# A change to a kernel

A Trainium2 kernel in Tile for eight cores. Each change is traced through the code before it is run; then its result is given, and at the end why.

## The inputs

From the reference program:

~~~python
kernel_name = 'mk_seq_postln_d1_jaxref_r4_756a73'
~~~

The reference program's inputs, by name, type and shape, before any split over the cores:

~~~text
L0_attn_batch: bfloat16 [16, 1024, 256]
L0_attn_W_qkv: bfloat16 [256, 768]
L0_attn_u_qkv: bfloat16 [768]
L0_attn_sigma_qkv: bfloat16 [1]
L0_attn_W_proj: bfloat16 [256, 256]
L0_attn_u_proj: bfloat16 [256]
L0_attn_sigma_proj: bfloat16 [1]
L0_ffn_weight_fp8: bfloat16 [256, 256]
L0_ffn_bias: bfloat16 [256]
L0_ffn_input_scale: bfloat16 [1]
L0_ffn_weight_scale: bfloat16 [1]
~~~

## The kernel

This version passes the check below.

~~~python
import numpy as np
import concourse.bass as bass
from concourse.kernels.custom_comms.mesh import tile_mesh_allgather_device
from concourse import mybir
from concourse.libnrt import PhysicalAddress, get_dma_mask_from_physical, logical_to_physical_core_id
F32 = mybir.dt.float32
BF16 = mybir.dt.bfloat16
I32 = mybir.dt.int32
ALU = mybir.AluOpType
ACTF = mybir.ActivationFunctionType
P = 128
D = 256
HEADS = 16
SEQ = 1024
NB = 2
NT = SEQ // P
EPS = 1e-5
CHUNKS = [(0, 0, 4), (1, 0, 4), (0, 4, 4), (1, 4, 2), (1, 6, 1), (1, 7, 1)]
CAPS = (1, 2, 2)
PEW = "pe"
PELAT = 1.2
DVE_AHEAD = 0.9
def input_shard_spec():
    return {"L0_attn_batch": (("core_a", "core_b", "hbm"), None, None)}
def super_units(heads, qt0, nqt):
    units = []
    m = 2 if nqt == 4 else 4
    for i in range(0, len(heads), m):
        some = heads[i:i + m]
        full = [(h, kt, qt0 + j) for h in some for kt in range(qt0) for j in range(nqt)]
        rows = [[(h, qt0 + j, qt0 + q) for q in range(j, nqt)] for j in range(nqt) for h in some]
        if nqt == 4:
            rows = rows[0:2] + [rows[2] + rows[6], rows[3] + rows[7], rows[4] + rows[5]]
        stream = [blk for row in rows for blk in row] + full
        assert len(stream) % 4 == 0
        for c in range(0, len(stream), 4):
            segs = []
            for h, kt, qt in stream[c:c + 4]:
                if segs and segs[-1][0] == h and segs[-1][1] == kt and segs[-1][2] + segs[-1][3] == qt:
                    segs[-1][3] += 1
                else:
                    segs.append([h, kt, qt, 1])
            units.append(segs)
    return units
def kernel(tc, ins, outs):
    nc = tc.nc
    x = ins["L0_attn_batch"]
    out = outs[0]
    par_np = np.zeros((P, 8), np.float32)
    for p in range(P):
        par_np[p, p // 16] = 1.0
    par_d = nc.inline_tensor(par_np, name="par_c")
    import contextlib
    with contextlib.ExitStack() as st:
        cpool = st.enter_context(tc.tile_pool(name="const", bufs=1))
        work = st.enter_context(tc.tile_pool(name="work", bufs=2))
        ppool = st.enter_context(tc.tile_pool(name="pp", bufs=9))
        spsum = st.enter_context(tc.tile_pool(name="spsum", bufs=1, space=bass.MemoryType.PSUM))
        mpsum = st.enter_context(tc.tile_pool(name="mpsum", bufs=3, space=bass.MemoryType.PSUM))
        xs = cpool.tile([P, NB * NT, D], BF16, name="xs")
        ident = cpool.tile([P, P], BF16, name="ident")
        par = cpool.tile([P, 8], F32, name="par")
        wqkv = cpool.tile([P, 2, 3 * D], BF16, name="wqkv")
        uq = cpool.tile([1, 3 * D], BF16, name="uq")
        wp = cpool.tile([P, 2, D], BF16, name="wp")
        up = cpool.tile([P, D], BF16, name="up")
        wf = cpool.tile([P, 2, D], BF16, name="wf")
        bias = cpool.tile([P, D], BF16, name="bias")
        scal = cpool.tile([P, 4], BF16, name="scal")
        xsrc = x.rearrange("b (t p) d -> p (b t) d", p=P)
        wsrc = ins["L0_attn_W_qkv"].rearrange("(c p) d -> p c d", p=P)
        nc.scalar.dma_start(out=uq[:], in_=ins["L0_attn_u_qkv"][:].unsqueeze(0))
        nc.sync.dma_start(out=wqkv[:, 0, :], in_=wsrc[:, 0, :])
        nc.scalar.dma_start(out=wqkv[:, 1, :], in_=wsrc[:, 1, :])
        nc.sync.dma_start(out=xs[:, 0:4, :], in_=xsrc[:, 0:4, :])
        nc.sync.dma_start(out=par[:], in_=par_d[:, :])
        nc.sync.dma_start(out=scal[:, 0:1], in_=ins["L0_attn_sigma_qkv"][:].partition_broadcast(P))
        nc.gpsimd.memset(ident[:], 1.0)
        nc.gpsimd.affine_select(out=ident[:], in_=ident[:], pattern=[[1, P]], compare_op=ALU.is_equal, fill=0.0,
                                base=0, channel_multiplier=-1)
        warm = cpool.tile([P, 1], F32, name="warm")
        nc.vector.memset(warm[:], 0.0)
        nc.scalar.activation(warm[:], warm[:], ACTF.Exp)
        ones = cpool.tile([P, P], F32, name="ones")
        nc.vector.memset(ones[:], 1.0)
        nc.sync.dma_start(out=xs[:, 8:12, :], in_=xsrc[:, 8:12, :])
        nc.sync.dma_start(out=wp[:], in_=ins["L0_attn_W_proj"].rearrange("(c p) d -> p c d", p=P))
        nc.sync.dma_start(out=up[:], in_=ins["L0_attn_u_proj"][:].partition_broadcast(P))
        nc.sync.dma_start(out=scal[:, 1:2], in_=ins["L0_attn_sigma_proj"][:].partition_broadcast(P))
        nc.sync.dma_start(out=scal[:, 2:3], in_=ins["L0_ffn_input_scale"][:].partition_broadcast(P))
        nc.sync.dma_start(out=scal[:, 3:4], in_=ins["L0_ffn_weight_scale"][:].partition_broadcast(P))
        nc.sync.dma_start(out=wf[:], in_=ins["L0_ffn_weight_fp8"].rearrange("(c p) d -> p c d", p=P))
        nc.sync.dma_start(out=bias[:], in_=ins["L0_ffn_bias"][:].partition_broadcast(P))
        nc.sync.dma_start(out=xs[:, 4:8, :], in_=xsrc[:, 4:8, :])
        nc.sync.dma_start(out=xs[:, 12:16, :], in_=xsrc[:, 12:16, :])
        kT = cpool.tile([P, 8, 2, NB * SEQ], BF16, name="kT")
        flags = cpool.tile([P, 8, 1], F32, name="flags")
        recs = cpool.tile([P, NB * NT * HEADS], F32, name="recs")
        rec_pos = [0]
        zero = cpool.tile([P, 512], BF16, name="zero")
        nc.gpsimd.memset(zero[:], 0.0)
        kTz = kT[:].rearrange("p a g t -> p (a g) t")
        def clear_k(blk):
            kz = kT[:, :, 1, 0:512] if blk == 0 else kTz[:, :, blk * 512:(blk + 1) * 512]
            nc.sync.dma_start(out=kz, in_=zero[:].unsqueeze(1).to_broadcast([P, 8 if blk == 0 else 16, 512]))
        ones_b = cpool.tile([1, P], BF16, name="ones_b")
        nc.vector.memset(ones_b[:], 1.0)
        half = cpool.tile([P, 4], F32, name="half")
        nc.gpsimd.memset(half[:], 0.5)
        mhalf = cpool.tile([P, 4], F32, name="mhalf")
        nc.gpsimd.memset(mhalf[:], -0.5)
        xT = cpool.tile([P, 2, NB * SEQ], BF16, name="xT")
        qT = cpool.tile([P, 2, NB * SEQ], BF16, name="qT")
        v17 = cpool.tile([P, NB * NT, HEADS, 17], BF16, name="v17")
        nc.gpsimd.memset(v17[:, :, :, 16:17], 1.0)
        osb = cpool.tile([P, NB * NT, D], BF16, name="osb")
        every = [nc.dram_tensor(f"every{ci}", [P, 7, c[2], D], BF16) for ci, c in enumerate(CHUNKS)]
        def sigma(w, u, ncols, nm, pool, tag, act):
            wu = cpool.tile([P, 2], F32, name=f"wu_{nm}")
            for c in range(2):
                junk = work.tile([P, 3 * D], BF16, tag="junk", name="junk")
                nc.vector.scalar_tensor_tensor(
                    out=junk[:, :ncols], in0=w[:, c, :], scalar=1.0, in1=u,
                    op0=ALU.mult, op1=ALU.mult, accum_out=wu[:, c:c + 1])
            wub = cpool.tile([P, 2], BF16, name=f"wub_{nm}")
            nc.vector.tensor_copy(wub[:], wu[:])
            yield 0.2, 1.2, True
            nch = ncols // P
            ps = pool.tile([P, 512], F32, tag=tag, name="sig_ps")
            for j in range(nch):
                for c in range(2):
                    nc.tensor.matmul(ps[:, j:j + 1], lhsT=w[:, c, j * P:(j + 1) * P], rhs=wub[:, c:c + 1],
                                     start=(c == 0), stop=(c == 1))
            yield PEW
            sq = cpool.tile([P, 2], F32, name=f"sq_{nm}")
            rsb = cpool.tile([P, 8], F32, name=f"rsb_{nm}")
            nc.vector.scalar_tensor_tensor(
                out=rsb[:, 6:8], in0=wub[:], scalar=1.0, in1=wub[:],
                op0=ALU.mult, op1=ALU.mult, accum_out=sq[:, 1:2])
            if act:
                nc.scalar.activation(rsb[:, :nch], ps[:, :nch], ACTF.Square, accum_out=sq[:, 0:1])
            else:
                nc.vector.tensor_copy(rsb[:, :nch], ps[:, :nch])
                nc.vector.scalar_tensor_tensor(
                    out=rsb[:, :nch], in0=rsb[:, :nch], scalar=1.0, in1=rsb[:, :nch],
                    op0=ALU.mult, op1=ALU.mult, accum_out=sq[:, 0:1])
            yield 0.2, 0.5, True
            tot = pool.tile([P, 512], F32, tag=tag, name="sig_tot")
            nc.tensor.matmul(tot[:, 0:2], lhsT=ones[:], rhs=sq[:], start=True, stop=True)
            yield PEW
            r = cpool.tile([P, 1], F32, name=f"r_{nm}")
            nc.vector.reciprocal(r[:], tot[:, 0:1])
            if act:
                nc.vector.scalar_tensor_tensor(out=qsc[:], in0=tot[:, 1:2], scalar=sig2[:], in1=r[:], op0=ALU.mult, op1=ALU.mult)
            ratio = cpool.tile([P, 1], F32, name=f"ratio_{nm}")
            nc.vector.tensor_tensor(ratio[:], tot[:, 1:2], r[:], op=ALU.mult)
            rat[nm] = ratio
            yield 0.2, 0.4
        rat = {}
        def k_mm(blk, g, pool, tag):
            tok = slice(blk * 512, (blk + 1) * 512)
            kp = pool.tile([P, 512], F32, tag=tag, name="k_ps")
            for h in range(2):
                nc.tensor.matmul(kp[:], lhsT=wqkv[:, h, D + g * P:D + (g + 1) * P], rhs=xT[:, h, tok],
                                 start=(h == 0), stop=(h == 1))
            kf = work.tile([P, 512], BF16, tag="kf", name="kf", bufs=3)
            return kp, kf
        def k_mask(blk, g, kf, which):
            tok = slice(blk * 512, (blk + 1) * 512)
            for a in which:
                nc.vector.tensor_scalar(kT[:, a, g, tok], kf[:], par[:, a:a + 1], None, op0=ALU.mult)
        def q_mm(blk, g, pool, tag):
            tok = slice(blk * 512, (blk + 1) * 512)
            qp = pool.tile([P, 512], F32, tag=tag, name="q_ps")
            for h in range(2):
                nc.tensor.matmul(qp[:], lhsT=wqkv[:, h, g * P:(g + 1) * P], rhs=xT[:, h, tok],
                                 start=(h == 0), stop=(h == 1))
            return qp
        def q_ev(blk, g, qp):
            tok = slice(blk * 512, (blk + 1) * 512)
            nc.vector.tensor_scalar(qT[:, g, tok], qp[:], qsc[:], None, op0=ALU.mult)
        def v_part(blk, tt, pool, tag, act):
            t0 = blk * 4
            vp = pool.tile([P, 2, D], F32, tag=tag, name="v_ps")
            for t in range(2):
                a = (t0 + tt * 2 + t) * P
                for h in range(2):
                    nc.tensor.matmul(vp[:, t, :], lhsT=xT[:, h, a:a + P], rhs=wqkv[:, h, 2 * D:3 * D],
                                     start=(h == 0), stop=(h == 1))
            yield PEW
            o, i = (v17[:, t0 + tt * 2:t0 + tt * 2 + 2, :, 0:16], vp[:].rearrange("p t (h e) -> p t h e", h=HEADS))
            if act:
                nc.scalar.activation(o, i, ACTF.Copy)
            else:
                nc.vector.tensor_copy(o, i)
            yield 0.2, 0.7, True
        def kq_gen(blk, g):
            kp, kf = k_mm(blk, g, mpsum, "m")
            yield PEW
            nc.vector.tensor_copy(kf[:], kp[:])
            tok = slice(blk * 512, (blk + 1) * 512)
            for a in range(8):
                nc.sync.dma_start(out=kT[16 * a:16 * a + 16, a, g, tok], in_=kf[16 * a:16 * a + 16, :])
            yield 0.2, 0.66, True
            qp = q_mm(blk, g, mpsum, "m")
            yield PEW
            q_ev(blk, g, qp)
            yield 0.2, 0.66, True
        def qkv_gen(blk):
            t0 = blk * 4
            tok = slice(blk * 512, (blk + 1) * 512)
            tp = mpsum.tile([P, 2, 512], BF16, tag="m", name="xt_ps")
            for h in range(2):
                for t in range(4):
                    nc.tensor.transpose(tp[:, h, t * P:(t + 1) * P], xs[:, t0 + t, h * P:(h + 1) * P], ident[:])
            yield PEW
            for h in range(2):
                nc.vector.tensor_copy(xT[:, h, tok], tp[:, h, :])
            yield 0.2, 1.2, True
            for g in range(2):
                yield from kq_gen(blk, g)
            if blk == 2:
                clear_k(1)
                clear_k(3)
            for tt in range(2):
                yield from v_part(blk, tt, mpsum, "m", False)
        M_ALL = {mybir.EngineType.PE, mybir.EngineType.Activation, mybir.EngineType.DVE, mybir.EngineType.SP}
        order = st.enter_context(tc.manual_schedule(engines=M_ALL))
        clear_k(0)
        clear_k(2)
        ub = spsum.tile([P, 2, 512], F32, tag="s2", name="ub")
        ub = ub[:].rearrange("p c w -> p (c w)")[:, 0:3 * D]
        for c in range(0, 3 * D, 512):
            w = min(512, 3 * D - c)
            nc.tensor.matmul(ub[:, c:c + w], lhsT=ones_b[:], rhs=uq[:, c:c + w], start=True, stop=True)
        xt_a = spsum.tile([P, 2, 512], F32, tag="s1", name="xt_a")
        xt_b = spsum.tile([P, 1, 512], F32, tag="s0", name="xt_b")
        sg = sigma(wqkv, ub, 3 * D, "qkv", mpsum, "m", True)
        next(sg)
        for h, tpp in enumerate((xt_a, xt_b)):
            tv = tpp[:, 0, :].bitcast(BF16)
            for t in range(4):
                nc.tensor.transpose(tv[:, t * P:(t + 1) * P], xs[:, t, h * P:(h + 1) * P], ident[:])
            if h == 0:
                nc.vector.tensor_copy(xT[:, h, 0:512], tv[:, 0:512])
            else:
                nc.scalar.activation(xT[:, h, 0:512], tv[:, 0:512], ACTF.Copy)
        kp0, kf0 = k_mm(0, 0, mpsum, "m")
        nc.scalar.activation(kf0[:], kp0[:], ACTF.Copy)
        next(sg)
        next(sg)
        qp0 = xt_a[:, 1, :]
        for h in range(2):
            nc.tensor.matmul(qp0, lhsT=wqkv[:, h, 0:P], rhs=xT[:, h, 0:512], start=(h == 0), stop=(h == 1))
        k_mask(0, 0, kf0, (0, 1))
        sig2 = cpool.tile([P, 1], F32, name="sig2")
        qsc = cpool.tile([P, 1], F32, name="qsc")
        nc.gpsimd.tensor_tensor(sig2[:], scal[:, 0:1], scal[:, 0:1], op=ALU.mult)
        nc.gpsimd.tensor_scalar(sig2[:], sig2[:], 0.25, None, op0=ALU.mult)
        next(sg)
        next(sg)
        nc.vector.tensor_scalar(qT[:, 0, 0:512], qp0, qsc[:], None, op0=ALU.mult)
        k_mask(0, 0, kf0, (2, 3, 4, 5, 6, 7))
        for _ in v_part(0, 0, mpsum, "m", False):
            pass
        def rest0():
            yield from kq_gen(0, 1)
        s12 = cpool.tile([P, 1], F32, name="s12")
        sc_f = cpool.tile([P, 4], F32, name="sc_f")
        inv_is = cpool.tile([P, 1], F32, name="inv_is")
        eps2 = cpool.tile([P, 1], F32, name="eps2")
        is2 = cpool.tile([P, 1], F32, name="is2")
        eis2 = cpool.tile([P, 1], F32, name="eis2")
        tail = [False]
        bias_z = cpool.tile([P, D], F32, name="bias_z")
        wfT = cpool.tile([P, 2, D], BF16, name="wfT")
        fsc = sc_f[:, 3:4]
        def prep():
            yield from sigma(wp, up[:], D, "proj", mpsum, "m", False)
            nc.vector.tensor_copy(sc_f[:], scal[:])
            r12 = cpool.tile([P, 1], F32, name="r12")
            root = cpool.tile([P, 1], F32, name="root12")
            nc.vector.tensor_tensor(r12[:], rat["qkv"][:], rat["proj"][:], op=ALU.mult)
            nc.gpsimd.tensor_tensor(root[:], r12[:], half[:, 0:1], op=ALU.pow)
            yield 1.8, 0.3
            nc.vector.scalar_tensor_tensor(out=s12[:], in0=root[:], scalar=sc_f[:, 0:1], in1=sc_f[:, 1:2], op0=ALU.mult, op1=ALU.mult)
            ais = cpool.tile([P, 1], F32, name="ais")
            nc.vector.scalar_tensor_tensor(out=ais[:], in0=sc_f[:, 2:3], scalar=-1.0, in1=sc_f[:, 2:3], op0=ALU.mult, op1=ALU.max)
            nc.vector.reciprocal(inv_is[:], ais[:])
            nc.vector.tensor_tensor(is2[:], ais[:], ais[:], op=ALU.mult)
            nc.vector.tensor_scalar(eis2[:], is2[:], EPS, None, op0=ALU.mult)
            nc.vector.scalar_tensor_tensor(out=eps2[:], in0=inv_is[:], scalar=EPS, in1=inv_is[:], op0=ALU.mult, op1=ALU.mult)
            nc.vector.tensor_scalar(bias_z[:], bias[:], inv_is[:], None, op0=ALU.mult)
            yield 0.2, 1.0, True
            wft_ps = mpsum.tile([P, 2, D], BF16, tag="m", name="wft_ps")
            for i in range(2):
                for o in range(2):
                    nc.tensor.transpose(wft_ps[:, i, o * P:(o + 1) * P], wf[:, o, i * P:(i + 1) * P], ident[:])
            yield PEW
            nc.vector.tensor_copy(wfT[:], wft_ps[:])
            yield 0.2, 0.4
        class Chunk:
            pass
        def make_chunk(ci, b, qt0, nqt):
            ch = Chunk()
            ch.ci, ch.b, ch.qt0, ch.nqt = ci, b, qt0, nqt
            ch.attn = work.tile([P, 4, D], BF16, tag="attn", name="attn")
            hgs = [(0, 0), (0, 1), (1, 0), (1, 1)]
            per = {1: 4, 2: 2, 3: 2, 4: 1}[nqt]
            ch.supers = [hgs[i:i + per] for i in range(0, 4, per)]
            ch.units = []
            ch.avt = {}
            ch.left = {}
            for si, sup in enumerate(ch.supers):
                heads = [(g, a) for (g, sh) in sup for a in range(4 * sh, 4 * sh + 4)]
                us = super_units(heads, qt0, nqt)
                ch.units += [(si, u) for u in us]
                ch.left[si] = len(us)
            return ch
        class Ent:
            pass
        class Grp:
            pass
        def emit_qk(G):
            ch = G.ch
            G.s_ps = spsum.tile([P, G.cap, 512], F32, tag="s%d" % G.slot, name="s_ps")
            for i, (si, segs) in enumerate(G.us):
                c0 = 0
                for ((g, a), kt, qlo, nq) in segs:
                    ktok = ch.b * SEQ + kt * P
                    qtok = ch.b * SEQ + qlo * P
                    nc.tensor.matmul(G.s_ps[:, i, c0:c0 + nq * P], lhsT=kT[:, a, g, ktok:ktok + P],
                                     rhs=qT[:, g, qtok:qtok + nq * P], start=True, stop=True)
                    c0 += nq * P
        def emit_exp(G):
            n = len(G.us)
            p_sb = ppool.tile([P, 2, 512], BF16, tag="p", name="p_sb")
            G.p_sb = p_sb
            nc.scalar.activation(p_sb[:, 0:n, :], G.s_ps[:, 0:n, :], ACTF.Exp)
            pos = []
            for i, (si, segs) in enumerate(G.us):
                c0 = 4 * i
                for (h, kt, qlo, nq) in segs:
                    if kt == qlo:
                        pos.append(c0)
                    c0 += nq
            pv = p_sb[:].rearrange("p c (j w) -> p (c j) w", w=P)
            while pos:
                n = 1
                if len(pos) > 1:
                    d = pos[1] - pos[0]
                    while n < len(pos) and pos[n] - pos[n - 1] == d:
                        n += 1
                v = pv[:, pos[0]:pos[n - 1] + 1:d, :] if n > 1 else pv[:, pos[0]:pos[0] + 1, :]
                nc.gpsimd.affine_select(out=v, in_=v, pattern=[[0, n], [1, P]],
                                        compare_op=ALU.is_ge, fill=0.0, base=0, channel_multiplier=-1)
                pos = pos[n:]
        def emit_av(G):
            ch = G.ch
            nqt, qt0, b = ch.nqt, ch.qt0, ch.b
            attn_v = ch.attn[:].rearrange("p t (g s x e) -> p t g s x e", g=2, s=2, x=4)
            done = 0.0
            for i, (si, segs) in enumerate(G.us):
                first = si not in ch.avt
                if first:
                    ch.avt[si] = mpsum.tile([P, nqt, len(ch.supers[si]), 4, 17], F32, tag="m", name="av_ps")
                av = ch.avt[si]
                ch.left[si] -= 1
                c0 = 0
                for bi, ((g, a), kt, qlo, nq) in enumerate(segs):
                    gi = ch.supers[si].index((g, a // 4))
                    for j in range(nq):
                        last = ch.left[si] == 0 and bi == len(segs) - 1 and j == nq - 1
                        nc.tensor.matmul(
                            av[:, qlo + j - qt0, gi, a % 4, :], lhsT=G.p_sb[:, i, c0:c0 + P],
                            rhs=v17[:, b * NT + kt, 8 * g + a, :],
                            start=first, stop=last, skip_group_check=True)
                        first = False
                        c0 += P
                if ch.left[si] == 0:
                    ng = len(ch.supers[si])
                    n0 = rec_pos[0]
                    rec_pos[0] += nqt * ng * 4
                    rec = recs[:, n0:n0 + nqt * ng * 4]
                    rv = rec.rearrange("p (t g r) -> p t g r", t=nqt, g=ng)
                    if ng == 4:
                        nc.vector.reciprocal(rv[:, 0], av[:, 0, :, :, 16])
                        nc.vector.tensor_tensor(
                            ch.attn[:, 0, :].rearrange("p (x e) -> p x e", e=16),
                            av[:, 0, :, :, 0:16].rearrange("p g x e -> p (g x) e"),
                            rec.unsqueeze(2).to_broadcast([P, 16, 16]), op=ALU.mult)
                        return 0.6
                    for gj, (gg, ss) in enumerate(ch.supers[si]):
                        nc.vector.reciprocal(rv[:, :, gj, :], av[:, :, gj, :, 16])
                        nc.vector.tensor_tensor(
                            attn_v[:, 0:nqt, gg, ss, :, :], av[:, :, gj, :, 0:16],
                            rv[:, :, gj, :].unsqueeze(3).to_broadcast([P, nqt, 4, 16]), op=ALU.mult)
                        done += 0.2 + 0.09 * nqt
            return done
        def post(ci, b, qt0, nqt, attn, exch=True):
            t0 = b * NT + qt0
            aT_ps = mpsum.tile([P, 2, 512], BF16, tag="m", name="aT_ps")
            for h in range(2):
                for t in range(nqt):
                    nc.tensor.transpose(aT_ps[:, h, t * P:(t + 1) * P], attn[:, t, h * P:(h + 1) * P], ident[:])
            aT = work.tile([P, 2, 256], BF16, tag="aT", name="aT", bufs=4)
            yield PEW
            nc.vector.tensor_copy(aT[:, :, :nqt * P], aT_ps[:, :, :nqt * P])
            yield 0.2, 0.07 + 0.13 * nqt, True
            y = work.tile([P, 2, D], F32, tag="y", name="y", bufs=4)
            mv = work.tile([P, 4, 2], F32, tag="mv", name="mv", bufs=4)
            rstd = work.tile([P, 4], F32, tag="rstd", name="rstd", bufs=4)
            x1 = work.tile([P, 2, D], F32, tag="x1", name="x1", bufs=4)
            x1b = work.tile([P, 2, D], F32, tag="x1b", name="x1b", bufs=4)
            def norm_stats(src, extra):
                bss = []
                for t in range(nqt):
                    bs = work.tile([P, 6], F32, tag="bs", name="bs", bufs=8)
                    nc.vector.bn_stats(out=bs[:], in_=src[:, t, :])
                    bss.append(bs)
                    yield 0, 0.335
                for t in range(nqt):
                    nc.vector.bn_aggr(out=mv[:, t, :], in_=bss[t][:])
                if tail[0]:
                    if extra:
                        nc.scalar.activation(rstd[:, :nqt], mv[:, :nqt, 1], ACTF.Sqrt, bias=eis2[:], scale=is2[:])
                    else:
                        nc.scalar.activation(rstd[:, :nqt], mv[:, :nqt, 1], ACTF.Sqrt, bias=eps2[:])
                    yield 0.6, 0.1
                    nc.vector.reciprocal(rstd[:, :nqt], rstd[:, :nqt])
                    return
                if extra:
                    nc.vector.tensor_scalar(rstd[:, :nqt], mv[:, :nqt, 1], EPS, is2[:], op0=ALU.add, op1=ALU.mult)
                else:
                    nc.vector.tensor_scalar(rstd[:, :nqt], mv[:, :nqt, 1], eps2[:], None, op0=ALU.add)
                nc.gpsimd.tensor_tensor(rstd[:, :nqt], rstd[:, :nqt], mhalf[:, :nqt], op=ALU.pow)
                yield 1.8, 0.45
            for tt in range(0, nqt, 2):
                n = min(2, nqt - tt)
                pj = mpsum.tile([P, 2, D], F32, tag="m", name="pj")
                for t in range(n):
                    for h in range(2):
                        nc.tensor.matmul(pj[:, t, :], lhsT=aT[:, h, (tt + t) * P:(tt + t + 1) * P], rhs=wp[:, h, :],
                                         start=(h == 0), stop=(h == 1))
                yield PEW
                nc.vector.scalar_tensor_tensor(
                    out=y[:, tt:tt + n, :], in0=pj[:, :n, :], scalar=s12[:], in1=xs[:, t0 + tt:t0 + tt + n, :],
                    op0=ALU.mult, op1=ALU.add)
                yield 0, 0.13 + 0.27 * n
            yield from norm_stats(y, True)
            xq = work.tile([P, 2, D], BF16, tag="xq", name="xq", bufs=4)
            pairs = [slice(t, min(t + 2, nqt)) for t in range(0, nqt, 2)]
            mags = [work.tile([P, 2, D], F32, tag="mag", name="mag", bufs=3) for _ in pairs]
            rqs = [work.tile([P, 2, D], F32, tag="rq", name="rq", bufs=3) for _ in pairs]
            for t in range(nqt):
                nc.vector.tensor_scalar(x1[:, t, :], y[:, t, :], mv[:, t, 0:1], rstd[:, t:t + 1],
                                        op0=ALU.subtract, op1=ALU.mult)
                if t % 2 == 1 or t == nqt - 1:
                    yield 0, 0.33 * nqt
            for ts, mag in zip(pairs, mags):
                nn = ts.stop - ts.start
                nc.vector.tensor_scalar(mag[:, :nn, :].bitcast(I32), x1[:, ts, :].bitcast(I32), 0x7F800000, 0x00400000,
                                        op0=ALU.bitwise_and, op1=ALU.bitwise_or)
            yield 0, 0.07 + 0.13 * nqt
            for ts, mag in zip(pairs, mags):
                nn = ts.stop - ts.start
                nc.vector.tensor_scalar(mag[:, :nn, :], mag[:, :nn, :], float(2 ** 20), 1.5 * 2 ** 14,
                                        op0=ALU.mult, op1=ALU.max)
            yield 0, 0.07 + 0.13 * nqt
            for ts, mag, rq in zip(pairs, mags, rqs):
                nn = ts.stop - ts.start
                nc.vector.tensor_tensor(rq[:, :nn, :], x1[:, ts, :], mag[:, :nn, :], op=ALU.add)
                yield 0, 0.07 + 0.27 * nn
            for i, (ts, mag, rq) in enumerate(zip(pairs, mags, rqs)):
                nn = ts.stop - ts.start
                nc.vector.tensor_tensor(xq[:, ts, :], rq[:, :nn, :], mag[:, :nn, :], op=ALU.subtract)
                yield 0, 0.07 + 0.27 * nn
            for t in range(nqt):
                nc.vector.tensor_tensor(x1b[:, t, :], x1[:, t, :], bias_z[:], op=ALU.add)
                yield 0.1, 0.33, t == nqt - 1
            qT_ps = mpsum.tile([P, 2, 512], BF16, tag="m", name="qT_ps")
            for h in range(2):
                for t in range(nqt):
                    nc.tensor.transpose(qT_ps[:, h, t * P:(t + 1) * P], xq[:, t, h * P:(h + 1) * P], ident[:])
            xqT = work.tile([P, 2, 256], BF16, tag="xqT", name="xqT", bufs=4)
            yield PEW
            nc.vector.tensor_scalar(xqT[:, :, :nqt * P], qT_ps[:, :, :nqt * P], 448.0, -448.0, op0=ALU.min, op1=ALU.max)
            yield 0.2, 0.07 + 0.13 * nqt, True
            for tt in range(0, nqt, 2):
                n = min(2, nqt - tt)
                fp = mpsum.tile([P, 2, D], F32, tag="m", name="fp")
                for t in range(n):
                    for h in range(2):
                        nc.tensor.matmul(fp[:, t, :], lhsT=xqT[:, h, (tt + t) * P:(tt + t + 1) * P], rhs=wfT[:, h, :],
                                         start=(h == 0), stop=(h == 1))
                yield PEW
                nc.vector.scalar_tensor_tensor(
                    out=y[:, tt:tt + n, :], in0=fp[:, :n, :], scalar=fsc, in1=x1b[:, tt:tt + n, :],
                    op0=ALU.mult, op1=ALU.add)
                yield 0, 0.13 + 0.27 * n
            yield from norm_stats(y, False)
            for t in range(nqt):
                nc.vector.tensor_scalar(osb[:, t0 + t, :], y[:, t, :], mv[:, t, 0:1], rstd[:, t:t + 1],
                                        op0=ALU.subtract, op1=ALU.mult)
            if exch:
                exchange(*((ci,) + CHUNKS[ci]))
        outv = out.rearrange("(r b) (t p) d -> r b p t d", r=8, p=P)
        with tc.collective(replica_groups=[list(range(8))], shared_outs=[e[:] for e in every] + [flags[:]], sems=len(CHUNKS) + 1) as cc:
            def exchange(ci, b, qt0, nqt):
                t0 = b * NT + qt0
                sl = slice(t0, t0 + nqt)
                for arm in tc.SwitchCoreId([mybir.EngineType.Pool, mybir.EngineType.SP], n=128):
                    rank = arm.logical % 8
                    base = arm.logical - rank
                    root = PhysicalAddress.from_phys(logical_to_physical_core_id(base, arm.node_id_4), node_id=arm.node_id_4)
                    if rank:
                        cc.remote_dma(every[ci][:, rank - 1, :, :], osb[:, sl, :], remote_sem=cc.sems[ci], pid=root.pnc,
                                      routing_id=root.rid, dma_engine_mask=get_dma_mask_from_physical(arm.pa.phys, root.phys))
                    else:
                        cc.wait_entry_barrier(synchronizes=[every[ci][:]])
                        total = sum(bin(get_dma_mask_from_physical(
                            logical_to_physical_core_id(base + r, arm.node_id_4), root.phys)).count("1") for r in range(1, 8))
                        cc.wait_inc(cc.sems[ci], total, acquire=[every[ci][:]])
                        nc.sync.dma_start(out=outv[0, b, :, qt0:qt0 + nqt, :], in_=osb[:, sl, :])
                        for t in range(nqt):
                            nc.sync.dma_start(out=outv[1:8, b, :, qt0 + t, :],
                                              in_=every[ci][:, :, t, :].rearrange("p r d -> r p d"))
            chunks = {}
            fill = []
            names = {}
            now = [0.0]
            def add(name, gen, pe=True):
                ent = Ent()
                ent.gen, ent.name, ent.ready, ent.pe, ent.wait = gen, name, now[0], pe, False
                fill.append(ent)
                names[name] = ent
            dve = [0.0]
            def step(ent):
                try:
                    y_ = next(ent.gen)
                except StopIteration:
                    fill.remove(ent)
                    names.pop(ent.name, None)
                    dve[0] = max(dve[0], now[0]) + 0.4
                    return
                if y_ is PEW:
                    ent.wait, ent.pe, ent.ready = True, False, now[0] + PELAT
                else:
                    ent.wait = False
                    dve[0] = max(dve[0], now[0]) + y_[1]
                    ent.ready = dve[0] + y_[0]
                    ent.pe = len(y_) > 2 and y_[2]
            def run_fill():
                pe_done = False
                while True:
                    waiting = any(e.wait for e in fill)
                    for ent in sorted(fill, key=lambda e: not e.wait):
                        if "prep" in names and ent.name.startswith("post"):
                            continue
                        if ent.pe:
                            if not waiting and not pe_done and ent.ready <= now[0] + 0.4:
                                pe_done = True
                                step(ent)
                                break
                        elif ent.ready <= max(now[0], dve[0]) and dve[0] < now[0] + DVE_AHEAD:
                            step(ent)
                            break
                    else:
                        return
            def drain(name):
                while name in names:
                    step(names[name])
            seq = []
            for ci, (b, qt0, nqt) in enumerate(CHUNKS):
                chunks[ci] = ch = make_chunk(ci, b, qt0, nqt)
                for u in ch.units:
                    if seq and seq[-1].ch is ch and len(seq[-1].us) < seq[-1].cap:
                        seq[-1].us.append(u)
                    else:
                        G = Grp()
                        G.ch, G.us, G.slot = ch, [u], len(seq) % len(CAPS)
                        G.cap = CAPS[G.slot]
                        seq.append(G)
            need = {1: "qkv2", 2: "qkv1", 3: "qkv3"}
            def qk(i):
                if i >= len(seq):
                    return
                G = seq[i]
                if G is not seq[0] and G.ch is not seq[i - 1].ch and G.ch.ci in need:
                    drain(need[G.ch.ci])
                if G.ch.ci == 0 and any(u[0] > 1 for u in G.us):
                    drain("rest0")
                emit_qk(G)
            add("rest0", rest0())
            add("qkv2", qkv_gen(2))
            add("prep", prep(), False)
            add("qkv1", qkv_gen(1))
            add("qkv3", qkv_gen(3))
            AHEAD, LAG = 3, 3
            nbad = cpool.tile([P, 2], F32, name="nbad")
            mine = cpool.tile([P, 1], F32, name="mine")
            nrec = NB * NT * HEADS
            nlast = CHUNKS[-1][2] * HEADS
            def guard_early():
                for i, lo, hi in ((0, 0, nrec - nlast),):
                    lim = work.tile([P, 256], F32, tag="lim", name="lim")
                    nc.vector.tensor_scalar(lim[:, lo:hi], recs[:, lo:hi], 1e-20, 1e20, op0=ALU.max, op1=ALU.min)
                    yield 0, 0.1
                    nc.vector.scalar_tensor_tensor(out=lim[:, lo:hi], in0=lim[:, lo:hi], scalar=1.0, in1=recs[:, lo:hi],
                                                   op0=ALU.mult, op1=ALU.not_equal, accum_out=nbad[:, i:i + 1])
                    yield 0, 0.1
            def av_step(j):
                ev = emit_av(seq[j])
                if ev:
                    dve[0] = max(dve[0], now[0] + 0.9) + ev
                pch = seq[j].ch
                if j + 1 < len(seq) and seq[j + 1].ch is not pch:
                    for o in range(0, pch.nqt, 2):
                        gen = post(pch.ci, pch.b, pch.qt0 + o, min(2, pch.nqt - o), pch.attn[:, o:, :], o + 2 >= pch.nqt)
                        add(f"post{pch.ci}_{o}", gen)
                        fill.insert(sum(e.name.startswith("post") for e in fill[:-1]), fill.pop())
                    if seq[j + 1].ch is seq[-1].ch:
                        add("guard0", guard_early(), False)
            for i in range(AHEAD):
                qk(i)
            for i, G in enumerate(seq):
                now[0] += 0.426 * len(G.us) + 0.05
                emit_exp(G)
                qk(i + AHEAD)
                if i == 0:
                    for _ in v_part(0, 1, mpsum, "m", False):
                        pass
                if i >= LAG:
                    av_step(i - LAG)
                if i < len(seq) - 3:
                    run_fill()
            for j in range(len(seq) - LAG, len(seq)):
                av_step(j)
            tail[0] = True
            def guard():
                for i, lo, hi in ((1, nrec - nlast, nrec),):
                    lim = work.tile([P, 256], F32, tag="lim", name="lim")
                    nc.vector.tensor_scalar(lim[:, lo:hi], recs[:, lo:hi], 1e-20, 1e20, op0=ALU.max, op1=ALU.min)
                    yield 0, 0.1
                    nc.vector.scalar_tensor_tensor(out=lim[:, lo:hi], in0=lim[:, lo:hi], scalar=1.0, in1=recs[:, lo:hi],
                                                   op0=ALU.mult, op1=ALU.not_equal, accum_out=nbad[:, i:i + 1])
                    yield 0, 0.1
                fps = mpsum.tile([P, 512], F32, tag="m", name="flag_ps")
                for i in range(2):
                    nc.tensor.matmul(fps[:, 0:1], lhsT=ones[:], rhs=nbad[:, i:i + 1], start=(i == 0), stop=(i == 1))
                yield 0, 0.1
                nc.vector.tensor_copy(mine[:], fps[:, 0:1])
                cc.remote_dma_broadcast_einops(flags[:], mine[:], remote_sem=cc.sems[len(CHUNKS)], repeat="R p f -> S p R f")
                cc.wait_inc(cc.sems[len(CHUNKS)], 16, acquire=[flags[:]])
                yield 0, 0.1
            nc.scalar.activation(warm[:], ones[:, 0:1], ACTF.Sqrt)
            ch = seq[-1].ch
            add("guard", guard())
            add("last", post(ch.ci, ch.b, ch.qt0, ch.nqt, ch.attn))
            while fill:
                for ent in list(reversed(fill)):
                    step(ent)
            assert rec_pos[0] == NB * NT * HEADS
            fsum = cpool.tile([P, 1], F32, name="fsum")
            flag = cpool.tile([P, 1], I32, name="flag")
            nc.vector.tensor_reduce(fsum[:], flags[:, :, 0], axis=mybir.AxisListType.X, op=ALU.add)
            nc.vector.tensor_scalar(flag[:], fsum[:], 0.0, 1.0, op0=ALU.add, op1=ALU.min)
        def careful():
            tail[0] = False
            neg = cpool.tile([P, P], F32, name="neg")
            nc.vector.memset(neg[:], 0.0)
            nc.gpsimd.affine_select(out=neg[:], in_=neg[:], pattern=[[-1, P]], compare_op=ALU.is_ge, fill=-3.0e38,
                                    base=0, channel_multiplier=1)
            for b in range(NB):
                for qt0 in (0, 4):
                    attn = work.tile([P, 4, D], BF16, tag="attn", name="attn")
                    for j in range(4):
                        qt = qt0 + j
                        n = (qt + 1) * P
                        q0 = b * SEQ + qt * P
                        for h in range(HEADS):
                            g, a = h // 8, h % 8
                            sp = spsum.tile([P, 2, 512], F32, tag="s1", name="sp")
                            sf = sp[:].rearrange("p c w -> p (c w)")
                            for c in range(0, n, 512):
                                w = min(512, n - c)
                                nc.tensor.matmul(sf[:, c:c + w], lhsT=qT[:, g, q0:q0 + P],
                                                 rhs=kT[:, a, g, b * SEQ + c:b * SEQ + c + w], start=True, stop=True)
                            nc.vector.tensor_tensor(sf[:, n - P:n], sf[:, n - P:n], neg[:], op=ALU.add)
                            mx = work.tile([P, 1], F32, tag="mx", name="mx")
                            nc.vector.tensor_reduce(mx[:], sf[:, 0:n], axis=mybir.AxisListType.X, op=ALU.max)
                            nc.vector.tensor_scalar(mx[:], mx[:], -1.0, None, op0=ALU.mult)
                            pr = ppool.tile([P, 2, 512], BF16, tag="p", name="pr")
                            pf = pr[:].rearrange("p c w -> p (c w)")
                            nc.scalar.activation(pf[:, 0:n], sf[:, 0:n], ACTF.Exp, bias=mx[:])
                            pt = spsum.tile([P, 8, P], BF16, tag="s0", name="pt")
                            for k in range(qt + 1):
                                nc.tensor.transpose(pt[:, k, :], pf[:, k * P:(k + 1) * P], ident[:])
                            pts = ppool.tile([P, 8, P], BF16, tag="p", name="pts")
                            nc.vector.tensor_copy(pts[:, 0:qt + 1, :], pt[:, 0:qt + 1, :])
                            ov = mpsum.tile([P, 512], F32, tag="m", name="ov")
                            for k in range(qt + 1):
                                nc.tensor.matmul(ov[:, 0:17], lhsT=pts[:, k, :], rhs=v17[:, b * NT + k, h, :],
                                                 start=(k == 0), stop=(k == qt))
                            rc = work.tile([P, 1], F32, tag="rc", name="rc")
                            nc.vector.reciprocal(rc[:], ov[:, 16:17])
                            nc.vector.tensor_scalar(attn[:, j, h * 16:(h + 1) * 16], ov[:, 0:16], rc[:], None, op0=ALU.mult)
                    for o in (0, 2):
                        for _ in post(0, b, qt0 + o, 2, attn[:, o:, :], exch=False):
                            pass
        bad = nc.values_load(flag[0:1, 0:1], min_val=0, max_val=1)
        with tc.If(bad > 0):
            careful()
            all_o = nc.dram_tensor("all_o", [8, P, NB * NT, D], BF16)
            my_o = nc.dram_tensor("my_o", [P, NB * NT, D], BF16)
            nc.sync.dma_start(out=my_o[:, :, :], in_=osb[:])
            tile_mesh_allgather_device(tc, all_o[:, :, :, :], my_o[:, :, :], replica_groups=[list(range(8))])
            for r in range(8):
                for b in range(NB):
                    nc.sync.dma_start(out=outv[r, b], in_=all_o[r, :, b * NT:(b + 1) * NT, :])
~~~

## The check

Each version is built for the chip and then run in the instruction-level simulator with its race detector on. The run must end, and the outputs must be finite and agree with the reference within bounds. A version can fail by a data race, a semaphore race, a deadlock, NaN or inf, wrong values, a read of memory that it has not written, or a refusal by the build. The simulator fills memory that was never written with NaN and refuses most reads of bytes that still belong to an earlier tile. Tile gives a tile its slot at its first write; tiles of one tag take their slots in the order in which the code first writes them, while other ready work may be reordered; a deadlock over slots is found when the kernel is built.

## Change 1, to the kernel above

~~~diff
--- before.py
+++ after.py
@@ -358,8 +358,7 @@
         def emit_av(G):
             ch = G.ch
             nqt, qt0, b = ch.nqt, ch.qt0, ch.b
-            attn_v = ch.attn[:].rearrange("p t (g s x e) -> p t g s x e", g=2, s=2, x=4)
-            done = 0.0
+            evs = []
             for i, (si, segs) in enumerate(G.us):
                 first = si not in ch.avt
                 if first:
@@ -378,25 +377,29 @@
                         first = False
                         c0 += P
                 if ch.left[si] == 0:
-                    ng = len(ch.supers[si])
-                    n0 = rec_pos[0]
-                    rec_pos[0] += nqt * ng * 4
-                    rec = recs[:, n0:n0 + nqt * ng * 4]
-                    rv = rec.rearrange("p (t g r) -> p t g r", t=nqt, g=ng)
-                    if ng == 4:
-                        nc.vector.reciprocal(rv[:, 0], av[:, 0, :, :, 16])
-                        nc.vector.tensor_tensor(
-                            ch.attn[:, 0, :].rearrange("p (x e) -> p x e", e=16),
-                            av[:, 0, :, :, 0:16].rearrange("p g x e -> p (g x) e"),
-                            rec.unsqueeze(2).to_broadcast([P, 16, 16]), op=ALU.mult)
-                        return 0.6
-                    for gj, (gg, ss) in enumerate(ch.supers[si]):
-                        nc.vector.reciprocal(rv[:, :, gj, :], av[:, :, gj, :, 16])
-                        nc.vector.tensor_tensor(
-                            attn_v[:, 0:nqt, gg, ss, :, :], av[:, :, gj, :, 0:16],
-                            rv[:, :, gj, :].unsqueeze(3).to_broadcast([P, nqt, 4, 16]), op=ALU.mult)
-                        done += 0.2 + 0.09 * nqt
-            return done
+                    evs.append((ch, si, av))
+            return evs
+        def evacuate(ch, si, av):
+            nqt = ch.nqt
+            attn_v = ch.attn[:].rearrange("p t (g s x e) -> p t g s x e", g=2, s=2, x=4)
+            ng = len(ch.supers[si])
+            n0 = rec_pos[0]
+            rec_pos[0] += nqt * ng * 4
+            rec = recs[:, n0:n0 + nqt * ng * 4]
+            rv = rec.rearrange("p (t g r) -> p t g r", t=nqt, g=ng)
+            if ng == 4:
+                nc.vector.reciprocal(rv[:, 0], av[:, 0, :, :, 16])
+                nc.vector.tensor_tensor(
+                    ch.attn[:, 0, :].rearrange("p (x e) -> p x e", e=16),
+                    av[:, 0, :, :, 0:16].rearrange("p g x e -> p (g x) e"),
+                    rec.unsqueeze(2).to_broadcast([P, 16, 16]), op=ALU.mult)
+                return 0.65
+            for gj, (gg, ss) in enumerate(ch.supers[si]):
+                nc.vector.reciprocal(rv[:, :, gj, :], av[:, :, gj, :, 16])
+                nc.vector.tensor_tensor(
+                    attn_v[:, 0:nqt, gg, ss, :, :], av[:, :, gj, :, 0:16],
+                    rv[:, :, gj, :].unsqueeze(3).to_broadcast([P, nqt, 4, 16]), op=ALU.mult)
+            return (0.3 + 0.09 * nqt) * ng
         def post(ci, b, qt0, nqt, attn, exch=True):
             t0 = b * NT + qt0
             aT_ps = mpsum.tile([P, 2, 512], BF16, tag="m", name="aT_ps")
@@ -535,6 +538,8 @@
                 fill.append(ent)
                 names[name] = ent
             dve = [0.0]
+            evict = [0.0]
+            pes = [0.0]
             def step(ent):
                 try:
                     y_ = next(ent.gen)
@@ -546,20 +551,21 @@
                 if y_ is PEW:
                     ent.wait, ent.pe, ent.ready = True, False, now[0] + PELAT
                 else:
+                    dve[0] = max(dve[0], now[0]) + y_[1]
+                    if ent.wait:
+                        evict[0] = dve[0]
                     ent.wait = False
-                    dve[0] = max(dve[0], now[0]) + y_[1]
                     ent.ready = dve[0] + y_[0]
                     ent.pe = len(y_) > 2 and y_[2]
             def run_fill():
-                pe_done = False
                 while True:
-                    waiting = any(e.wait for e in fill)
+                    busy = any(e.wait for e in fill) + len(evacs) + (evict[0] > now[0] + 0.3)
                     for ent in sorted(fill, key=lambda e: not e.wait):
                         if "prep" in names and ent.name.startswith("post"):
                             continue
                         if ent.pe:
-                            if not waiting and not pe_done and ent.ready <= now[0] + 0.4:
-                                pe_done = True
+                            if busy == 0 and pes[0] >= 1 and ent.ready <= now[0] + 0.4:
+                                pes[0] = 0
                                 step(ent)
                                 break
                         elif ent.ready <= max(now[0], dve[0]) and dve[0] < now[0] + DVE_AHEAD:
@@ -609,18 +615,25 @@
                     nc.vector.scalar_tensor_tensor(out=lim[:, lo:hi], in0=lim[:, lo:hi], scalar=1.0, in1=recs[:, lo:hi],
                                                    op0=ALU.mult, op1=ALU.not_equal, accum_out=nbad[:, i:i + 1])
                     yield 0, 0.1
+            evacs = []
             def av_step(j):
-                ev = emit_av(seq[j])
-                if ev:
-                    dve[0] = max(dve[0], now[0] + 0.9) + ev
+                for ev in emit_av(seq[j]):
+                    evacs.append([now[0] + 0.9, ev, None])
                 pch = seq[j].ch
                 if j + 1 < len(seq) and seq[j + 1].ch is not pch:
-                    for o in range(0, pch.nqt, 2):
-                        gen = post(pch.ci, pch.b, pch.qt0 + o, min(2, pch.nqt - o), pch.attn[:, o:, :], o + 2 >= pch.nqt)
-                        add(f"post{pch.ci}_{o}", gen)
-                        fill.insert(sum(e.name.startswith("post") for e in fill[:-1]), fill.pop())
-                    if seq[j + 1].ch is seq[-1].ch:
-                        add("guard0", guard_early(), False)
+                    evacs[-1][2] = (pch, seq[j + 1].ch is seq[-1].ch)
+            def flush(all_=False):
+                while evacs and (all_ or evacs[0][0] <= now[0]):
+                    _, ev, done = evacs.pop(0)
+                    dve[0] = max(dve[0], now[0]) + evacuate(*ev)
+                    if done:
+                        pch, near_end = done
+                        for o in range(0, pch.nqt, 2):
+                            gen = post(pch.ci, pch.b, pch.qt0 + o, min(2, pch.nqt - o), pch.attn[:, o:, :], o + 2 >= pch.nqt)
+                            add(f"post{pch.ci}_{o}", gen)
+                            fill[-1].ready = dve[0] + 0.2
+                        if near_end:
+                            add("guard0", guard_early(), False)
             for i in range(AHEAD):
                 qk(i)
             for i, G in enumerate(seq):
@@ -630,12 +643,15 @@
                 if i == 0:
                     for _ in v_part(0, 1, mpsum, "m", False):
                         pass
+                flush()
                 if i >= LAG:
                     av_step(i - LAG)
                 if i < len(seq) - 3:
+                    pes[0] += len(G.us) / 2.5
                     run_fill()
             for j in range(len(seq) - LAG, len(seq)):
                 av_step(j)
+            flush(True)
             tail[0] = True
             def guard():
                 for i, lo, hi in ((1, nrec - nlast, nrec),):
~~~

### Trace

1. The hunks, in order.
- `emit_av` no longer evacuates; it returns `(ch, si, av)` triples. PSUM tag `m` (3 slots).
- The new `evacuate` writes `recs` and `ch.attn` (tag `attn`, pool `work`, `bufs=2`) from `av`.
- New cells `evict` and `pes`. `step` stamps `evict`. `run_fill` replaces `waiting`/`pe_done` by `busy == 0` and `pes[0] >= 1`.
- `av_step` queues evacuations due at `now + 0.9`. `flush` emits them and adds the `post` generators at the end of `fill`. The line `fill.insert(sum(e.name.startswith("post") ...), fill.pop())` is gone.
- The main loop calls `flush()` before `av_step`, accrues `pes`, and ends with `flush(True)`. Semaphores are untouched.

2. Names and operands. `evacs` is bound before the first `run_fill` call. `evacuate` repeats the old operands, with one PSUM input per VectorE instruction. For one-tile chunks `per` is 4, so `ng == 4` still occurs only with `nqt == 1`. `evacs[-1][2]` is set only after a chunk's last unit, which has just appended an entry. `rec_pos` advances in the same FIFO order and still ends at 512.

3. Group numbering. Chunk units are 40, 40, 104, 44, 28, 32. With caps 1, 2, 2, the chunks take groups 0–23, 24–47, 48–110, 111–137, 138–154 and 155–173. Supers finish at groups 5, 11, 17, 23; then 29, 35, 41, 47; then 63, 79, 94, 110. Model time at iteration 3k is 0.476 + 2.28k, at 3k+1 it is 1.378 + 2.28k, and at 3k+2 it is 2.28 + 2.28k.

4. Question: can late evacuation exhaust the three `m` slots? At i=20 super 2 of chunk 0 finishes, and at i=21 `drain("qkv2")` runs before its flush. Live are the pending `av`, at most one waiting fill tile (`busy` admits one), and one drained tile at a time, so three. The drains at i=45 and i=108 give at most three as well. In group 79 one super ends and the next starts: pending, new and one waiting tile, three again. No overflow arises from this alone, as each drained tile's copy precedes the next drained tile.

5. Question: does anything still force a chunk's `post` to read `attn` before the slot is reused? Chunks 0, 1 and 2 each have an `attn` tile and there are two slots. Chunk 2's first write therefore needs chunk 0's tile released, which requires the transposes of both `post0_0` and `post0_2`: `nc.tensor.transpose(aT_ps[...], attn[:, t, ...], ident[:])`. Previously the posts were moved to the front of `fill`. Now they stand behind `qkv1` and `qkv3`, so the host schedule must be run.

6. Up to i=28. `prep` takes a DVE step at i=0; `rest0` issues at i=1 and 4 and ends at i=7. `qkv2` issues at i=10 (`tp`), 16 and 19, with `prep` at i=13. The drain at i=21 sets `evict` to 19.816, so PE fill resumes at i=25 (19.618) with `prep`. Group 23 is done at i=26 (20.52) and due at 21.42; i=28 (21.898) flushes it and appends `post0_0` and `post0_2` after `prep`, `qkv1`, `qkv3`.

7. i=28 to 45. `if "prep" in names and ent.name.startswith("post")` bars posts until `prep` ends. At i=28 `qkv1` issues `tp`. At i=31 (24.178) `evict` is 24.476 and `qkv1` is ready at 24.676, above 24.578, so `qkv3` issues its `tp`. `prep` issues `wft_ps` at i=35 and stops at i=38. Then `qkv1`, earlier in the list, issues at i=40 and 43. i=45 drains it, which sets `evict` to 38.056.

8. i=46 to 67. `busy` clears at i=49 (37.858), and `qkv3` is ahead of the posts. It issues its K at i=49; VectorE follows at i=50. Its Q issues at i=52, then the second K at 55, Q at 58, V at 61 and V at 64. From i=52 on, each DVE step comes two groups after its PE step and the next PE step one group later: for example, at i=57 (43.796) `dve` becomes 44.456 and ready 44.656, and at i=58 (44.698) `qkv3` is eligible first. The last V copy is emitted at i=66 (50.636). No trip in this stretch gives a post a PE step, as a waiting tile, `evict`, `pes` or `qkv3` itself takes it.

9. Meanwhile `av_step(63)` at i=66 completes chunk 2's super 0, due at 51.536. At i=67 the time is 51.538, so `flush` emits `evacuate`. Its `tensor_tensor` first-writes chunk 2's `attn`. Neither `post0` generator has emitted a transpose at this point, and both slots belong to chunks 0 and 1. This VectorE instruction waits for PE instructions that come later in the code.

10. Question: can the PE run ahead and free the slot? `order = st.enter_context(tc.manual_schedule(engines=M_ALL))` fixes the code's order on PE and DVE. After the flush, `av_step(64)` opens super 1's `av`. Held in `m` are super 0's `av` (its reader is the blocked `tensor_tensor`) and super 1's `av`. `post0_0` can take the third slot for `aT_ps`, but its `tensor_copy` to `aT` is behind the blocked instruction. `post0_2`'s `aT_ps` then has no slot, and chunk 0's `attn` is released only after `post0_2` transposes. The cycle is closed: VectorE waits for the `attn` slot, which waits for `post0_2`'s transposes, which wait for an `m` slot, which waits for VectorE.

11. The remaining places. `flush(True)` precedes the tail, so the final `recs` are written before `guard`. The tail loop and the collective lines are unchanged.

12. Weighing. The three-slot PSUM question alone closes. The decisive loss is the removed reordering line: by the host model `qkv3` holds every PE turn from i=49 to 64, so chunk 2 needs an `attn` buffer before chunk 0 has been read. The margin is wide, since both posts are unstarted at i=67. The order is fixed while the kernel is traced, so the cycle is present on every run. The forecast is a slot deadlock, expected to be found during the build.

Verdict before the run: it deadlocks (chance of passing: 7 in 100).

### Result

The version deadlocked.

~~~text
concourse.bass_interp.DeadlockException: Deadlock detected!
Tile attn_247 (needed by I-1416, InstTensorTensor from kernel.py::399) is waiting for a slot of tag 'attn' (without tag= or offset=, a tile's tag is its name) of pool 'work' (bufs=2); all of that tag's slots are held by attn_245, attn_246.
If the tiles on a line above must be live at the same time, raise bufs= for their tag or give some of them another tag.
Core 0, ins I-1483, InstTensorCopy from kernel.py::411 deadlocked waiting for instruction I-1416, InstTensorTensor from kernel.py::399 to start in instruction I-1483
Core 0, ins I-1499, InstMatmult from kernel.py::446 deadlocked waiting for instruction I-1483, InstTensorCopy from kernel.py::411 to complete in instruction I-1499
Core 0, ins I-1500, InstMatmult from kernel.py::446 deadlocked waiting for instruction I-1483, InstTensorCopy from kernel.py::411 to complete in instruction I-1500
Core 0, ins I-1500, InstMatmult from kernel.py::446 deadlocked waiting for instruction I-1499, InstMatmult from kernel.py::446 to start in instruction I-1500
Core 0, ins I-1501, InstMatmult from kernel.py::446 deadlocked waiting for instruction I-1500, InstMatmult from kernel.py::446 to start in instruction I-1501
Core 0, ins I-1508, InstMatmult from kernel.py::332 deadlocked waiting for instruction I-1502, I
~~~

## Trying a fix

Step 9 found this fault: `attn_247` is chunk 2's `attn`, I-1416 at line 399 is its `tensor_tensor` in `evacuate`, and `attn_245`, `attn_246` are chunks 0 and 1. The cut message then shows I-1483, a `post` copy, behind I-1416. Posts need their place ahead of `qkv3` back.

~~~diff
--- before.py
+++ after.py
@@ -633,4 +633,5 @@
                             add(f"post{pch.ci}_{o}", gen)
                             fill[-1].ready = dve[0] + 0.2
+                            fill.insert(sum(e.name.startswith("post") for e in fill[:-1]), fill.pop())
                         if near_end:
                             add("guard0", guard_early(), False)
~~~

`prep` still ends near i=38. `post0_0` then gets the PE turn near i=40, and `post0_2` should get one in the low fifties, after the drain of `qkv1` at i=45 and before chunk 2's first write at i=67. That drain meets one pending `av`, one waiting post tile and one drained tile, so three `m` slots. The new risk is too many posts at once for the four `y` or three `mag` slots, since PE turns are scarcer; the gaps between chunks look wide enough. Chance of passing: 85 in 100.

The patched version passed the check.

The check passes, so the restored `fill.insert` line cures the fault, with both `attn` slots unchanged; the patched version was not run on a chip. It gives up the change's placing of posts behind `qkv1` and `qkv3`, and keeps the deferred evacuation and the PE pacing. The result shows no iteration numbers, so the forecast's i=40 and low fifties remain host-model estimates.

## Why change 1 failed

The deciding rule is that a tile takes its slot at its first write, and a reused slot comes free only after the earlier tile's readers. The first half is in the check's statement of Tile, and the message fits the second: it names `attn_245` and `attn_246` as holding all of the tag's slots. Before the change, the `fill.insert` line in `av_step` put posts ahead of `qkv1` and `qkv3`. `tc.manual_schedule` keeps the code's order on VectorE and PE, so a blocked first write cannot let later work of its own engine pass.

On a chip. The build stops while the instructions are being ordered, so no program exists and nothing reaches a chip.

The trace in hindsight. The forecast was right. Step 9 decided it, and its times recount: 50.636 + 0.9 = 51.536, and i=67 stands at 51.538. Step 5 had found the removed ordering line, and the patched version passes with that line back.

Step 10's last link, "which wait for an `m` slot", is not what the print shows. The printed chain goes through PE order instead: the matmul I-1499 waits for the copy I-1483 and holds the later PE instructions. No printed line names an `m` slot, so `m` pressure in the failing order stays open. The patched version passes with three `m` slots.

Step 2 has a wrong number: it says that `rec_pos` "still ends at 512". `NB * NT * HEADS` is 2 * 8 * 16 = 256, the width of `recs` and the value that the closing `assert` demands. The cycle does not turn on it.

To carry over. When a change reorders host-generated work under a fixed engine order, find for each pool tag the first write that reuses a slot. Check that every access to the old tile is issued earlier in the code than that write, or can run without anything behind it.
